# A change to a kernel

A Trainium2 kernel in Tile. Each change is traced through the code before it is run; then its result is given, and at the end why.

## The inputs

The reference program's inputs, by name, type and shape:

~~~text
L0_attn_x: float32 [16, 256, 128]
L0_attn_ln_g: float32 [128]
L0_attn_ln_b: float32 [128]
L0_attn_w_qkv: float32 [1024, 128]
L0_attn_w_out: float32 [128, 512]
L0_ffn_router_w: float32 [128, 8]
L0_ffn_router_b: float32 [8]
L0_ffn_sw1: float32 [128, 256]
L0_ffn_sb1: float32 [256]
L0_ffn_sw2: float32 [256, 128]
L0_ffn_sb2: float32 [128]
L0_ffn_rw1: float32 [8, 128, 256]
L0_ffn_rb1: float32 [8, 256]
L0_ffn_rw2: float32 [8, 256, 128]
L0_ffn_rb2: float32 [8, 128]
L1_attn_ln_w: float32 [128]
L1_attn_ln_b: float32 [128]
L1_attn_uv_w: float32 [640, 128]
L1_attn_uv_b: float32 [640]
L1_attn_gamma: float32 [2, 128]
L1_attn_beta: float32 [2, 128]
L1_attn_w: float32 [127]
L1_attn_o_w: float32 [128, 256]
L1_attn_o_b: float32 [128]
L1_ffn_gate_w: float32 [32, 128]
L1_ffn_gate_bias: float32 [32]
L1_ffn_expert_gate: float32 [32, 64, 128]
L1_ffn_expert_up: float32 [32, 64, 128]
L1_ffn_expert_down: float32 [32, 128, 64]
L1_ffn_shared_gate: float32 [128, 128]
L1_ffn_shared_up: float32 [128, 128]
L1_ffn_shared_down: float32 [128, 128]
~~~

## The kernel

This version passes the check below. Parts that the changes do not touch are left out, as marked.

~~~python
import math
from contextlib import ExitStack
import numpy as np
import concourse.bass as bass
import concourse.tile as tile
from concourse import mybir
from concourse.masks import make_identity
from concourse._compat import with_exitstack
F32 = mybir.dt.float32
I32 = mybir.dt.int32
U32 = mybir.dt.uint32
AF = mybir.ActivationFunctionType
ALU = mybir.AluOpType
AX = mybir.AxisListType
PSUM = bass.MemoryType.PSUM
P = 128
B, N, D = 16, 256, 128
T = B * N
G = 512
NG = T // G
NC = G // P
HEADS, DH = 8, 64
E0, H0 = 8, 256
E1, I1 = 32, 64
NGRP = 4
GE = E1 // NGRP
RT = 256
NT0 = 2 * T // RT + E0 - 1
W0 = 2 * H0 + 2
EPS = 1e-5
NEG = -3.4028234663852886e38
TAKEN = -(2.0 ** 127)
ROUTED = 2.5
VEC = {}
# ... lines 35 to 37 left out
NVEC = sum(k for _, k in VEC.values())
@with_exitstack
def two_layers(ctx: ExitStack, tc: tile.TileContext, a: dict, out: bass.AP):
    nc = tc.nc
    x_d = a["x"]
    const = ctx.enter_context(tc.tile_pool(name="const", bufs=1))
    keep = ctx.enter_context(tc.tile_pool(name="keep", bufs=NG))
    small = ctx.enter_context(tc.tile_pool(name="small", bufs=4))
    ps = ctx.enter_context(tc.tile_pool(name="ps", bufs=1, space=PSUM))
    rows = ctx.enter_context(tc.tile_pool(name="rows", bufs=2, space=bass.MemoryType.DRAM))
    banks = {"s": 2, "t": 2, "o": 1, "mm": 3}
    turn = [["mm"], 0]
    def bank(tag, name):
        return ps.tile([P, G], F32, tag=tag, name=name, bufs=banks[tag])
    def mm_tile(name):
        tags, n = turn
        turn[1] += 1
        return bank(tags[n % len(tags)], name)
    def acc_tile(name):
        return bank("t", name)
    def load(name, shape, src=None, eng=None, pool=const):
        t = pool.tile(shape, F32, tag=name, name=name)
        (eng or nc.scalar).dma_start(out=t, in_=a[name] if src is None else src)
        return t
    xs = []
    for g in range(NG):
        xg = const.tile([P, NC, D], F32, tag=f"x{g}", name=f"x{g}")
        xs.append(xg)
    x_r = x_d.rearrange("(g c p) d -> g p c d", p=P, c=NC)
    nc.sync.dma_start(out=xs[0], in_=x_r[0])
    vec = load("vec", [P, NVEC])
    first = ExitStack()
    w_a = first.enter_context(tc.tile_pool(name="w_a", bufs=1))
    wv = load("wv", [P, 512], pool=w_a)
    wqk = load("wqk", [P, 512], pool=w_a)
    wqks = load("wqks", [P, 512], pool=w_a)
    cosq = load("cosq", [P, N], pool=w_a, eng=nc.sync)
    sinq = load("sinq", [P, N], pool=w_a, eng=nc.sync)
    cosk = load("cosk", [P, N], pool=w_a, eng=nc.sync)
    sink = load("sink", [P, N], pool=w_a, eng=nc.sync)
    mask = load("mask", [P, 2, N], pool=w_a, eng=nc.sync)
    wo = load("wo", [P, 4, D], pool=w_a)
    rtw = load("rtw", [P, E0])
    rtb = load("rtb", [P, NC, E0], src=a["rtb"].partition_broadcast(P))
    tie0 = load("tie0", [P, E0 * E0], src=a["tie0"].partition_broadcast(P))
    for g in range(1, NG):
        nc.sync.dma_start(out=xs[g], in_=x_r[g])
    upper = load("upper", [P, P])
    steps = load("steps", [P, T // RT], src=a["steps"].partition_broadcast(P))
    tiles = load("tiles", [P, NT0], src=a["tiles"].partition_broadcast(P))
    sw1 = load("sw1", [P, H0])
    sw2 = load("sw2", [P, 2, D])
    rb2 = load("rb2", [E0, D])
    gtw = load("gtw", [P, E1])
    gtb = load("gtb", [P, NC, E1], src=a["gtb"].partition_broadcast(P))
    tieg = load("tieg", [P, NGRP * NGRP], src=a["tieg"].partition_broadcast(P))
    def col(name, i=0):
        at = VEC[name][0] + i
        return vec[:, at : at + 1]
    ident = const.tile([P, P], F32, tag="ident", name="ident")
    make_identity(nc, ident)
    mhalf = const.tile([P, NC], F32, tag="mhalf", name="mhalf")
    nc.gpsimd.memset(mhalf, -0.5)
    ones = const.tile([P, P], F32, tag="ones", name="ones")
    nc.gpsimd.memset(ones, 1.0)
    xn_all = w_a.tile([P, NG * NC, D], F32, tag="xn_all", name="xn_all")
    rk_all = const.tile([P, NG * NC, E0], F32, tag="rk_all", name="rk_all")
    pr_all = const.tile([P, NG * NC, E0], F32, tag="pr_all", name="pr_all")
    w0_all = const.tile([P, NG * NC, E0], F32, tag="w0_all", name="w0_all")
    slot_w = const.tile([P, 2, NG * NC], F32, tag="slot_w", name="slot_w")
    slot_at = const.tile([P, 2, NG * NC], U32, tag="slot_at", name="slot_at")
    tile_off = const.tile([P, NT0], I32, tag="tile_off", name="tile_off")
    x_rows = rows.tile([NT0 * RT, D], F32, tag="x_rows", name="x_rows", bufs=1)
    y_rows = rows.tile([NT0 * RT, D], F32, tag="y_rows", name="y_rows", bufs=1)
    def normalise(dst, src, name):
        st = small.tile([P, NC, 6], F32, tag="bst", name=f"bst_{name}")
        mv = small.tile([P, NC, 2], F32, tag="bmv", name=f"bmv_{name}")
        for c in range(NC):
            nc.vector.bn_stats(out=st[:, c, :], in_=src[:, c, :])
        for c in range(NC):
            nc.vector.bn_aggr(out=mv[:, c, :], in_=st[:, c, :])
        ve = small.tile([P, NC], F32, tag="bve", name=f"bve_{name}")
        nc.vector.tensor_scalar(ve, mv[:, :, 1], EPS, None, ALU.add)
        rs = small.tile([P, NC], F32, tag="brs", name=f"brs_{name}")
        nc.gpsimd.tensor_tensor(rs, ve, mhalf, ALU.pow)
        for c in range(NC):
            nc.vector.tensor_scalar(
                dst[:, c, :], src[:, c, :], mv[:, c, 0:1], rs[:, c : c + 1], ALU.subtract, ALU.mult
            )
        return mv[:, :, 1], rs
    def normalise_again(dst, src, var, rs, name):
        ve = small.tile([P, NC], F32, tag="bve2", name=f"bve2_{name}")
        nc.vector.tensor_tensor(ve, rs, rs, ALU.mult)
        nc.vector.tensor_tensor(ve, ve, var, ALU.mult)
        nc.vector.tensor_scalar(ve, ve, EPS, None, ALU.add)
        r2 = small.tile([P, NC], F32, tag="brs2", name=f"brs2_{name}")
        nc.gpsimd.tensor_tensor(r2, ve, mhalf, ALU.pow)
        for c in range(NC):
            nc.vector.tensor_scalar(dst[:, c, :], src[:, c, :], r2[:, c : c + 1], None, ALU.mult)
    def transposed(src, name):
        t = mm_tile(name)
        for c in range(NC):
            nc.tensor.transpose(t[:, c * P : (c + 1) * P], src[:, c, :], ident)
        return t
    def weights_transposed(w, n, pool, name):
        t = mm_tile(f"{name}_ps")
        for c in range(NC):
            nc.tensor.transpose(t[:n, c * P : (c + 1) * P], w[:, c, :], ident)
        s = pool.tile([n, G], F32, tag=name, name=name)
        nc.vector.tensor_copy(s, t[:n, :])
        return s
    def stored(wT, n, name):
        d = rows.tile([n, G], F32, tag=f"rows{n}", name=f"rows_{name}")
        nc.sync.dma_start(out=d, in_=wT)
        return d
    def before(rank, v, tie, n, name):
        v_o = v.unsqueeze(2).to_broadcast([P, NC, n, n])
        v_i = v.unsqueeze(3).to_broadcast([P, NC, n, n])
        gt = small.tile([P, NC, n, n], F32, tag=f"gt{n}", name=f"gt_{name}")
        eq = small.tile([P, NC, n, n], F32, tag=f"eq{n}", name=f"eq_{name}")
        nc.vector.tensor_tensor(gt, v_o, v_i, ALU.is_gt)
        nc.vector.tensor_tensor(eq, v_o, v_i, ALU.is_equal)
        nc.vector.tensor_tensor(
            eq.rearrange("p c i j -> p c (i j)"),
            eq.rearrange("p c i j -> p c (i j)"),
            tie.unsqueeze(1).to_broadcast([P, NC, n * n]),
            ALU.mult,
        )
        nc.vector.tensor_tensor(gt, gt, eq, ALU.add)
        nc.vector.tensor_reduce(rank, gt, AX.X, ALU.add)
    def route0(g, xnT):
        ps_r = mm_tile(f"rt_{g}")
        ps_r = ps_r[:, : NC * E0].rearrange("p (c e) -> p c e", e=E0)
        for c in range(NC):
            nc.tensor.matmul(ps_r[:, c, :], xnT[:, c * P : (c + 1) * P], rtw, start=True, stop=True)
        lg = small.tile([P, NC, E0], F32, tag="lg", name=f"lg_{g}")
        nc.vector.tensor_tensor(lg, ps_r, rtb, ALU.add)
        mx = small.tile([P, NC], F32, tag="rmx", name=f"rmx_{g}")
        nc.vector.tensor_reduce(mx, lg, AX.X, ALU.max)
        nc.vector.tensor_tensor(lg, lg, mx.unsqueeze(2).to_broadcast([P, NC, E0]), ALU.subtract)
        pr = pr_all[:, g * NC : (g + 1) * NC, :]
        nc.scalar.activation(pr, lg, AF.Exp)
        sm = small.tile([P, NC], F32, tag="rsm", name=f"rsm_{g}")
        nc.vector.tensor_reduce(sm, pr, AX.X, ALU.add)
        nc.vector.reciprocal(sm, sm)
        nc.vector.tensor_tensor(pr, pr, sm.unsqueeze(2).to_broadcast([P, NC, E0]), ALU.mult)
        before(rk_all[:, g * NC : (g + 1) * NC, :], pr, tie0, E0, f"r0_{g}")
    scattered = []
    def places0(wk):
        nch = NG * NC
        fl = lambda t: t.rearrange("p n e -> p (n e)")
        top, sel = (wk.tile([P, nch, E0], F32, tag=f"m{i}", name=f"m{i}", bufs=1) for i in range(2))
        nc.vector.tensor_scalar(fl(sel), fl(rk_all), 2.0, None, ALU.is_lt)
        nc.vector.tensor_scalar(fl(top), fl(rk_all), 0.0, None, ALU.is_equal)
        nc.vector.tensor_tensor(fl(w0_all), fl(sel), fl(pr_all), ALU.mult)
        acc = sel
        for i in range(5):
            k = 1 << i
            nxt = wk.tile([P, nch, E0], F32, tag=f"cum{i % 2}", name=f"cum{i}", bufs=1)
            nc.vector.tensor_copy(nxt[:, :k, :], acc[:, :k, :])
            nc.vector.tensor_tensor(nxt[:, k:, :], acc[:, k:, :], acc[:, : nch - k, :], ALU.add)
            acc = nxt
        ex = wk.tile([P, nch, E0], F32, tag="ex", name="ex", bufs=1)
        nc.vector.tensor_tensor(ex, acc, sel, ALU.subtract)
        pos_ps = mm_tile("pos_ps")[:, : nch * E0]
        nc.tensor.matmul(pos_ps, upper, fl(sel), start=True, stop=False)
        nc.tensor.matmul(pos_ps, ones, fl(ex), start=False, stop=True)
        cnt = mm_tile("cnt_ps")[:, :E0]
        nc.tensor.matmul(cnt, ones, acc[:, nch - 1, :], start=True, stop=True)
        ns = T // RT
        full = wk.tile([P, E0, ns], F32, tag="full", name="full", bufs=1)
        nc.vector.tensor_tensor(
            full, cnt.unsqueeze(2).to_broadcast([P, E0, ns]), steps.unsqueeze(1).to_broadcast([P, E0, ns]), ALU.is_gt
        )
        used = wk.tile([P, E0], F32, tag="used", name="used", bufs=1)
        nc.vector.tensor_reduce(used, full, AX.X, ALU.add)
        low = wk.tile([P, E0, E0], F32, tag="low", name="low", bufs=1)
        nc.vector.tensor_tensor(
            low, used.unsqueeze(1).to_broadcast([P, E0, E0]), tie0.rearrange("p (i j) -> p i j", j=E0), ALU.mult
        )
        begin = wk.tile([P, E0], F32, tag="begin", name="begin", bufs=1)
        nc.vector.tensor_reduce(begin, low, AX.X, ALU.add)
        row0 = wk.tile([P, E0], F32, tag="row0", name="row0", bufs=1)
        nc.vector.tensor_scalar(row0, begin, float(RT), None, ALU.mult)
        pos = wk.tile([P, nch, E0], F32, tag="pos", name="pos", bufs=1)
        nc.vector.tensor_tensor(
            pos, pos_ps.rearrange("p (n e) -> p n e", e=E0), row0.unsqueeze(1).to_broadcast([P, nch, E0]), ALU.add
        )
        nc.vector.tensor_tensor(fl(sel), fl(sel), fl(top), ALU.subtract)
        for s, m in enumerate((top, sel)):
            at = wk.tile([P, nch, E0], F32, tag="at", name=f"at{s}", bufs=1)
            nc.vector.tensor_tensor(at, m, pos, ALU.mult)
            atr = wk.tile([P, nch], F32, tag="atr", name=f"atr{s}", bufs=1)
            nc.vector.tensor_reduce(atr, at, AX.X, ALU.add)
            nc.vector.tensor_copy(slot_at[:, s, :], atr)
        for s, m in enumerate((top, sel)):
            nc.vector.tensor_tensor(m, m, pr_all, ALU.mult)
            nc.vector.tensor_reduce(slot_w[:, s, :], m, AX.X, ALU.add)
        le = wk.tile([P, NT0, E0], F32, tag="le", name="le", bufs=1)
        nc.vector.tensor_tensor(
            le, begin.unsqueeze(1).to_broadcast([P, NT0, E0]), tiles.unsqueeze(2).to_broadcast([P, NT0, E0]), ALU.is_le
        )
        ex_t = wk.tile([P, NT0], F32, tag="ex_t", name="ex_t", bufs=1)
        nc.vector.tensor_reduce(ex_t, le, AX.X, ALU.add)
        nc.vector.tensor_scalar(ex_t, ex_t, -1.0, None, ALU.add)
        off = wk.tile([P, NT0], F32, tag="off", name="off", bufs=1)
        nc.vector.tensor_scalar(off, ex_t, float(P), None, ALU.mult)
        nc.vector.tensor_copy(tile_off, off)
    def scatter0(chunks, behind):
        with tc.issue_after(behind.ins):
            for n in chunks:
                for s in range(2):
                    ins = nc.gpsimd.indirect_dma_start(
                        out=x_rows, out_offset=bass.IndirectOffsetOnAxis(ap=slot_at[:, s, n : n + 1], axis=0),
                        in_=xn_all[:, n, :], in_offset=None, bounds_check=NT0 * RT - 1, oob_is_err=True,
                    )
                    if scattered:
                        tc.declare_no_dep(ins.ins, group="places", reason="no two of them write the same row")
                    tc.add_to_no_dep_group("places", ins.ins)
                    scattered.append(ins)
    yTs, xnTs, again = [], [], {}
    with first as pa:
        wk = pa.enter_context(tc.tile_pool(name="wkA", bufs=2))
        gate = [None]
        def routed(g):
            with tc.issue_after(gate[0].ins) if gate[0] is not None else ExitStack():
                xn = xn_all[:, g * NC : (g + 1) * NC, :]
                again[g] = normalise(xn, xs[g], f"a{g}")
            t = transposed(xn, f"xnT_{g}")
            xnT = keep.tile([P, G], F32, tag="xnT", name=f"xnTs_{g}")
            nc.scalar.copy(xnT, t)
            route0(g, xnT)
            xnTs.append(xnT)
        xhTs0, vs, oTs, heads = {}, {}, {}, {}
        def prepare(g):
            xh = wk.tile([P, NC, D], F32, tag="xh", name=f"xh_{g}", bufs=1)
            normalise_again(xh, xn_all[:, g * NC : (g + 1) * NC, :], *again[g], f"b{g}")
            t = transposed(xh, f"xhT_{g}")
            xhT = wk.tile([P, G], F32, tag="xhT", name=f"xhTs_{g}")
            nc.scalar.activation(xhT, t, AF.Identity, bias=col("ln_b"), scale=col("ln_g"))
            xhTs0[g] = xhT
            vs[g] = wk.tile([P, NC, 512], F32, tag="v", name=f"v_{g}")
        def values(g, c):
            pv = mm_tile(f"pv_{g}_{c}")
            nc.tensor.matmul(pv, xhTs0[g][:, c * P : (c + 1) * P], wv, start=True, stop=True)
            nc.scalar.copy(vs[g][:, c, :], pv)
        def over(t):
            return t.unsqueeze(1).to_broadcast([P, 2, N])
        last_add = [None]
        def rotated(n):
            g, hp = divmod(n, 4)
            h = slice(hp * P, (hp + 1) * P)
            pq = mm_tile(f"pq_{g}_{hp}")
            nc.tensor.matmul(pq, wqk[:, h], xhTs0[g], start=True, stop=True)
            pw = mm_tile(f"pw_{g}_{hp}")
            nc.tensor.matmul(pw, wqks[:, h], xhTs0[g], start=True, stop=True)
            got = []
            for what, cs, sn in (("q", cosq, sinq), ("k", cosk, sink)):
                r = wk.tile([P, 2, N], F32, tag=f"rot{what}", name=f"{what}_{g}_{hp}", bufs=3)
                s = wk.tile([P, 2, N], F32, tag="rots", name=f"s{what}_{g}_{hp}", bufs=3)
                nc.vector.tensor_tensor(r, pq.rearrange("p (b n) -> p b n", n=N), over(cs), ALU.mult)
                nc.vector.tensor_tensor(s, pw.rearrange("p (b n) -> p b n", n=N), over(sn), ALU.mult)
                last_add[0] = nc.gpsimd.tensor_tensor(r, r, s, ALU.add)
                got.append(r)
            heads[n] = got
        def scores(s):
            q, k = heads[s // 2]
            b = s % 2
            pr = wk.tile([P, 2, 2, N], F32, tag="pr", name=f"p_{s}", bufs=4)
            mx = small.tile([P, 4], F32, tag="amx", name=f"mx_{s}")
            nm = small.tile([P, 4], F32, tag="anm", name=f"nm_{s}")
            sm = small.tile([P, 4], F32, tag="asm", name=f"sm_{s}")
            sp = [bank("s", f"s_{s}_{h}").rearrange("p (i j) -> p i j", j=N) for h in range(2)]
            for i in range(2):
                for h in range(2):
                    rows = slice(h * DH, (h + 1) * DH)
                    nc.tensor.matmul(
                        sp[h][:, i, :], q[rows, b, i * P : (i + 1) * P], k[rows, b, :], start=True, stop=True
                    )
            for h in range(2):
                for i in range(2):
                    nc.vector.tensor_tensor_reduce(
                        out=pr[:, h, i, :], in0=sp[h][:, i, :], in1=mask[:, i, :], scale=1.0, scalar=NEG,
                        op0=ALU.add, op1=ALU.max, accum_out=mx[:, 2 * h + i : 2 * h + i + 1],
                    )
                gate[0] = nc.vector.tensor_scalar(nm[:, 2 * h : 2 * h + 2], mx[:, 2 * h : 2 * h + 2], -1.0, None, ALU.mult)
            for h in range(2):
                for i in range(2):
                    row = pr[:, h, i, :]
                    n = 2 * h + i
                    nc.scalar.activation(
                        row, row, AF.Exp, bias=nm[:, n : n + 1], scale=1.0, accum_out=sm[:, n : n + 1]
                    )
            nc.vector.reciprocal(sm, sm)
            for h in range(2):
                for i in range(2):
                    row = pr[:, h, i, :]
                    nc.vector.tensor_scalar(row, row, sm[:, 2 * h + i : 2 * h + i + 1], None, ALU.mult)
            return pr
        def turned0(s, pr):
            pT = wk.tile([P, 2, 2, N], F32, tag="pT", name=f"pT_{s}")
            for h in range(2):
                tp = bank("t", f"t_{s}_{h}")
                for j in range(2):
                    for i in range(2):
                        at = j * N + i * P
                        nc.tensor.transpose(tp[:, at : at + P], pr[:, h, i, j * P : (j + 1) * P], ident)
                nc.scalar.copy(pT[:, h].rearrange("p j i -> p (j i)"), tp)
            return pT
        def attended(s, pT):
            g, (hp, b) = s // 8, divmod(s % 8, 2)
            if s % 8 == 0:
                oTs[g] = wk.tile([P, 4, G], F32, tag="oT", name=f"oT_{g}")
            op = bank("o", f"o_{s}")[:, :N]
            for j in range(2):
                for h in range(2):
                    nc.tensor.matmul(
                        op[h * DH : (h + 1) * DH, :],
                        vs[g][:, 2 * b + j, (2 * hp + h) * DH : (2 * hp + h + 1) * DH],
                        pT[:, h, j, :], start=(j == 0), stop=(j == 1),
                    )
            nc.scalar.copy(oTs[g][:, hp, b * N : (b + 1) * N], op)
        def project(g):
            oT = oTs.pop(g)
            yp = mm_tile(f"y0_{g}")
            for hp in range(4):
                nc.tensor.matmul(yp, wo[:, hp, :], oT[:, hp, :], start=(hp == 0), stop=(hp == 3))
            yT = keep.tile([P, G], F32, tag="yT", name=f"yT_{g}")
            nc.scalar.activation(yT, yp, AF.Identity, bias=col("sb2"))
            yTs.append(yT)
        NS = NG * 8
        state = {}
        with tc.manual_schedule(engines={mybir.EngineType.PE}):
            routed(0)
            prepare(0)
            rotated(0)
            for c in range(NC):
                values(0, c)
            for s in range(-2, NS):
                g, r = divmod(s, 8)
                if s >= 0:
                    pT = turned0(s, state.pop(s))
                if s + 2 < NS:
                    state[s + 2] = scores(s + 2)
                if s >= 0:
                    attended(s, pT)
                if s % 2 == 0 and s // 2 + 2 < NS // 2:
                    rotated(s // 2 + 2)
                if s < 0:
                    continue
                if r == 0 and g > 0:
                    project(g - 1)
                if r in (1, 4) and len(xnTs) < NG:
                    routed(len(xnTs))
                if r == 2 and g + 1 < NG:
                    prepare(g + 1)
                if r in (3, 5, 6, 7) and g + 1 < NG:
                    values(g + 1, (3, 5, 6, 7).index(r))
                if s == 8:
                    zero = w_a.tile([P, 2 * D], F32, tag="zero", name="zero")
                    with tc.issue_after(last_add[0].ins):
                        nc.gpsimd.memset(zero, 0.0)
                    x_r0 = x_rows.rearrange("(t p c) d -> p t (c d)", p=P, c=2)
                    nc.sync.dma_start(out=x_r0, in_=zero.unsqueeze(1).to_broadcast([P, NT0, 2 * D]))
                if s == 33:
                    places0(wk)
                if 40 <= s < 56 and s % 2 == 0:
                    at = 2 * (s - 40)
                    scatter0(range(at, at + 4), last_add[0])
            project(NG - 1)
    turn[0] = ["mm", "s", "mm", "o", "mm", "s"]
    late = ctx.enter_context(tc.tile_pool(name="late", bufs=1))
    spread = ctx.enter_context(tc.tile_pool(name="spread", bufs=4))
# ... lines 411 to 413 left out
    uvs = load("uvs", [P, P], pool=late, eng=nc.sync)
    vb = load("vb", [P, 256], src=a["vb"].partition_broadcast(P), pool=late, eng=nc.sync)
    cosr = load("cosr", [P, N], pool=late, eng=nc.sync)
    sinr = load("sinr", [P, N], pool=late, eng=nc.sync)
# ... lines 418 to 422 left out
    with ExitStack() as pb:
        wk = pb.enter_context(tc.tile_pool(name="wkB", bufs=2))
        def shared0(g):
            wT = weights_transposed(w0_all[:, g * NC : (g + 1) * NC], E0, wk, "wT0")
            yp = acc_tile(f"y1_{g}")
            nc.tensor.matmul(yp, rb2, wT, start=True, stop=False)
            for c in range(2):
                hp = mm_tile(f"hs_{g}_{c}")
                nc.tensor.matmul(hp, sw1[:, c * P : (c + 1) * P], xnTs[g], start=True, stop=True)
                h = wk.tile([P, G], F32, tag="hs", name=f"hss_{g}_{c}", bufs=4)
                nc.scalar.activation(h, hp, AF.Gelu, bias=col("sb1", c))
                nc.tensor.matmul(yp, sw2[:, c, :], h, start=False, stop=(c == 1))
            nc.vector.tensor_tensor(yTs[g], yTs[g], yp, ALU.add)
        xr = x_rows.rearrange("(t c p) d -> t p c d", p=P, c=2)
        yr = y_rows.rearrange("(t c p) d -> t p c d", p=P, c=2)
        offs = {}
        def fetched(t):
            if t % 8 == 0:
                n = min(8, NT0 - t)
                got = nc.values_load_multi_w_load_instructions(
                    tile_off[0:1, t : t + n], engines=[mybir.EngineType.SP], min_val=0, max_val=(E0 - 1) * P,
                    skip_runtime_bounds_check_because="a count of comparisons, from 0 to 7, times 128",
                )[1]
                for i in range(n):
                    offs[t + i] = got[i]
            we = wk.tile([P, W0], F32, tag="we", name=f"we_{t}", bufs=6)
            nc.sync.dma_start(out=we, in_=a["ex0"][bass.ds(offs[t], P), :])
            xt = wk.tile([P, 2, D], F32, tag="xt", name=f"xt_{t}", bufs=6)
            ins = nc.sync.dma_start(out=xt, in_=xr[t])
            for sc in scattered:
                tc.add_manual_dep(
# ... lines 454 to 457 left out
        def turned(t, we, xt):
            tp = mm_tile(f"xtT_{t}")[:, :RT]
            for c in range(2):
                nc.tensor.transpose(tp[:, c * P : (c + 1) * P], xt[:, c, :], ident)
            xT = wk.tile([P, RT], F32, tag="xT", name=f"xT_{t}", bufs=4)
            nc.vector.tensor_copy(xT, tp)
            return we, xT
        def hidden(t, we, xT):
            hp = mm_tile(f"h0_{t}").rearrange("p (c t) -> p c t", t=RT)
            h = wk.tile([P, 2, RT], F32, tag="h", name=f"h0s_{t}", bufs=4)
            for c in range(2):
                nc.tensor.matmul(hp[:, c, :], we[:, c * P : (c + 1) * P], xT, start=True, stop=True)
            for c in range(2):
                at = 2 * H0 + c
                nc.scalar.activation(h[:, c, :], hp[:, c, :], AF.Gelu, bias=we[:, at : at + 1])
            return we, h
        def down(t, we, h):
            yp = mm_tile(f"yr_{t}")[:, : 2 * D].rearrange("p (c d) -> p c d", d=D)
            for ch in range(2):
                for c in range(2):
                    nc.tensor.matmul(
                        yp[:, ch, :], h[:, c, ch * P : (ch + 1) * P], we[:, H0 + c * D : H0 + (c + 1) * D],
                        start=(c == 0), stop=(c == 1),
                    )
            y = wk.tile([P, 2, D], F32, tag="yt", name=f"yt_{t}", bufs=4)
            nc.vector.tensor_copy(y, yp)
            nc.sync.dma_start(out=yr[t], in_=y)
        for g in range(NG):
            shared0(g)
        stage = [fetched, turned, hidden, down]
        at = [0, 4, 5, 6]
        state = {}
        for t in range(NT0 + at[-1]):
            for f, d in zip(stage, at):
                i = t - d
                if 0 <= i < NT0:
                    state[i] = f(i, *state.get(i, ()))
        eg = load("eg", [P, E1 // 2, P], pool=late, eng=nc.sync)
        eu = load("eu", [P, E1 // 2, P], pool=late, eng=nc.sync)
        ed = load("ed", [P, E1 // 2, D], pool=late, eng=nc.sync)
    with ExitStack() as pc:
        wk = pc.enter_context(tc.tile_pool(name="wkC", bufs=2))
        xn1Ts, xhTs, scs = {}, {}, {}
        def finish0(g):
            yg = wk.tile([P, NC * 2, D], F32, tag="yg", name=f"yg_{g}", bufs=1)
            for c in range(NC):
                for s in range(2):
                    nc.gpsimd.indirect_dma_start(
                        out=yg[:, 2 * c + s, :], out_offset=None, in_=y_rows,
                        in_offset=bass.IndirectOffsetOnAxis(
                            ap=slot_at[:, s, g * NC + c : g * NC + c + 1], axis=0
                        ),
                        bounds_check=NT0 * RT - 1, oob_is_err=True,
                    )
            yield
            t = transposed(yTs[g].rearrange("p (c t) -> p c t", t=P), f"yt_{g}")
            nc.vector.tensor_tensor(xs[g], xs[g], t.rearrange("p (c d) -> p c d", d=D), ALU.add)
            for c in range(NC):
                for s in range(2):
                    nc.vector.scalar_tensor_tensor(
                        xs[g][:, c, :], yg[:, 2 * c + s, :], slot_w[:, s, g * NC + c : g * NC + c + 1],
                        xs[g][:, c, :], ALU.mult, ALU.add,
                    )
            yield
            xn = wk.tile([P, NC, D], F32, tag="xn", name=f"xn1_{g}")
            again = normalise(xn, xs[g], f"c{g}")
            nc.gpsimd.tensor_tensor(xs[g], xs[g], xn, ALU.add)
            t = transposed(xn, f"xn1T_{g}")
            xnT = wk.tile([P, G], F32, tag="xn1T", name=f"xn1Ts_{g}")
            nc.scalar.copy(xnT, t)
            xn1Ts[g] = xnT
            yield
            xh = wk.tile([P, NC, D], F32, tag="xh", name=f"xh1_{g}")
            normalise_again(xh, xn, *again, f"d{g}")
            t = transposed(xh, f"xh1T_{g}")
            xhT = wk.tile([P, G], F32, tag="xh1T", name=f"xh1Ts_{g}")
            nc.scalar.activation(xhT, t, AF.Identity, bias=col("ln_b1"), scale=col("ln_w1"))
            xhTs[g] = xhT
            yield
            gl = mm_tile(f"gl_{g}")
            for c in range(NC):
                nc.tensor.matmul(
                    gl[:, c * E1 : (c + 1) * E1], xnT[:, c * P : (c + 1) * P], gtw, start=True, stop=True
                )
            sc = wk.tile([P, NC, E1], F32, tag="sc", name=f"sc_{g}")
            nc.scalar.activation(sc.rearrange("p c e -> p (c e)"), gl[:, : NC * E1], AF.Sigmoid)
            scs[g] = sc
            yield
        def route1(g):
            sc = scs[g]
            ch = small.tile([P, NC, E1], F32, tag="ch", name=f"ch_{g}")
            nc.vector.tensor_tensor(ch, sc, gtb, ALU.add)
            t8 = small.tile([P, NC * NGRP, 8], F32, tag="t8", name=f"t8_{g}")
            chg = ch.rearrange("p c (q e) -> p (c q) e", e=GE)
            for n in range(NC * NGRP):
                nc.vector.max(out=t8[:, n, :], in_=chg[:, n, :])
            gs = small.tile([P, NC, NGRP], F32, tag="gsum", name=f"gs_{g}")
            nc.vector.tensor_tensor(gs.rearrange("p c q -> p (c q)"), t8[:, :, 0], t8[:, :, 1], ALU.add)
            rk = small.tile([P, NC, NGRP], F32, tag="grk", name=f"grk_{g}")
            before(rk, gs, tieg, NGRP, f"r1_{g}")
            nc.vector.tensor_scalar(rk, rk, 2.0, None, ALU.is_lt)
            nc.vector.tensor_tensor(
                chg, chg, rk.rearrange("p c q -> p (c q)").unsqueeze(2).to_broadcast([P, NC * NGRP, GE]), ALU.mult
            )
            nc.vector.tensor_scalar(ch, ch, 0.0, None, ALU.add)
            m8 = small.tile([P, NC, 8], F32, tag="m8", name=f"m8_{g}")
            rp = small.tile([P, NC, E1], F32, tag="rp", name=f"rp_{g}")
# ... lines 565 to 570 left out
            w = small.tile([P, NC, E1], F32, tag="w1", name=f"w1_{g}")
            nc.vector.scalar_tensor_tensor(w, rp, TAKEN, sc, ALU.is_equal, ALU.mult)
            sm = small.tile([P, NC], F32, tag="wsm", name=f"wsm_{g}")
# ... lines 574 to 581 left out
            for q in range(E1 // 4):
                bc = spread.tile([P, 2, G], F32, tag="bc", name=f"bc1_{g}_{q}")
# ... lines 584 to 590 left out
        def gau(g, zp):
            xhT = xhTs[g]
            u = wk.tile([P, 2, G], F32, tag="u", name=f"u_{g}", bufs=1)
            base = []
            for what, w, b in (("b", uvb, col("bb")), ("s", uvs, col("bsb"))):
                pb_ = mm_tile(f"pb{what}_{g}")
                nc.tensor.matmul(pb_, w, xhT, start=True, stop=True)
                t = wk.tile([P, G], F32, tag=f"base{what}", name=f"base{what}_{g}", bufs=1)
                nc.scalar.activation(t, pb_, AF.Silu, bias=b)
                base.append(t)
            v = wk.tile([P, NC, 256], F32, tag="v1", name=f"v1_{g}")
# ... lines 602 to 614 left out
            for n in range(2):
                r = wk.tile([P, 2, N], F32, tag=f"r1{n}", name=f"r1{n}_{g}")
                s = wk.tile([P, 2, N], F32, tag="r1s", name=f"r1s{n}_{g}")
# ... lines 618 to 625 left out
            gated = wk.tile([P, 2, G], F32, tag="gated", name=f"gated_{g}")
            yield
            kerns = []
            for b in range(2):
# ... lines 630 to 634 left out
                kn = wk.tile([P, 2, N], F32, tag="kn", name=f"kn_{g}_{b}")
# ... lines 636 to 656 left out
        def finish1(g, zp):
            z = wk.tile([P, G], F32, tag="z", name=f"z_{g}", bufs=1)
            nc.scalar.activation(z, zp, AF.Identity, bias=col("ob"))
            t = transposed(z.rearrange("p (c t) -> p c t", t=P), f"zt_{g}")
            o = wk.tile([P, NC, D], F32, tag="o", name=f"out_{g}")
            nc.vector.tensor_tensor(o, xs[g], t.rearrange("p (c d) -> p c d", d=D), ALU.add)
            nc.sync.dma_start(out=out.rearrange("(g c p) d -> g p c d", p=P, c=NC)[g], in_=o)
        last = None
        for _ in finish0(0):
            pass
        wT = None
        for g in range(NG):
# ... lines 669 to 678 left out
            for n in range(-1, E1 // 2):
# ... lines 680 to 684 left out
                h = wk.tile([P, G], F32, tag="h1", name=f"h1_{g}_{n}", bufs=4)
# ... lines 686 to 706 left out
def _tables():
# ... lines 708 to 713 left out
    scale = sbase[None, :] ** ((t[:, None] - 192.0) / 64.0)
    def rows(m):
        return np.ascontiguousarray(np.tile(m.T, (4, 1)).astype(f))
# ... lines 717 to 727 left out
    c["cosr"] = np.tile(np.cos(ang).T, (2, 1)).astype(f)
# ... lines 729 to 734 left out
def _laid_out(v):
# ... lines 736 to 743 left out
    d["rtb"] = np.tile(v["L0_ffn_router_b"], (NC, 1))
# ... lines 745 to 751 left out
    def swap(m):
        return np.concatenate([m[64:], m[:64]])
# ... lines 754 to 762 left out
    d["gtb"] = np.tile(v["L1_ffn_gate_bias"], (NC, 1))
    for n, src in (("eg", "expert_gate"), ("eu", "expert_up")):
# ... lines 765 to 768 left out
    ga, be = v["L1_attn_gamma"], v["L1_attn_beta"]
# ... lines 770 to 778 left out
def kernel(**inputs):
# ... lines 780 to 784 left out
    for name, m in arrays.items():
        given[f"in_{name}_dram"] = m
        args[name] = nc.dram_tensor(f"in_{name}_dram", m.shape, mybir.dt.from_np(m.dtype), kind="ExternalInput").ap()
    got = nc.dram_tensor("out_0_dram", (T, D), F32, kind="ExternalOutput").ap()
# ... lines 789 to 793 left out
~~~

## The check

Each version is built for the chip and then run in the instruction-level simulator with its race detector on. The run must end, and the outputs must be finite and agree with the reference within bounds. A version can fail by a data race, a semaphore race, a deadlock, NaN or inf, wrong values, a read of memory that it has not written, or a refusal by the build. The simulator fills memory that was never written with NaN and refuses most reads of bytes that still belong to an earlier tile. Tile gives a tile its slot at its first write; tiles of one tag take their slots in the order in which the code first writes them, while other ready work may be reordered; a deadlock over slots is found when the kernel is built.

## Change 1, to the kernel above

~~~diff
--- before.py
+++ after.py
@@ -101,6 +101,7 @@
     ones = const.tile([P, P], F32, tag="ones", name="ones")
     nc.gpsimd.memset(ones, 1.0)
     xn_all = w_a.tile([P, NG * NC, D], F32, tag="xn_all", name="xn_all")
+    r2_all = const.tile([P, NG, NC], F32, tag="r2_all", name="r2_all")
     rk_all = const.tile([P, NG * NC, E0], F32, tag="rk_all", name="rk_all")
     pr_all = const.tile([P, NG * NC, E0], F32, tag="pr_all", name="pr_all")
     w0_all = const.tile([P, NG * NC, E0], F32, tag="w0_all", name="w0_all")
@@ -125,13 +126,13 @@
                 dst[:, c, :], src[:, c, :], mv[:, c, 0:1], rs[:, c : c + 1], ALU.subtract, ALU.mult
             )
         return mv[:, :, 1], rs
-    def normalise_again(dst, src, var, rs, name):
+    def again(r2, var, rs, name):
         ve = small.tile([P, NC], F32, tag="bve2", name=f"bve2_{name}")
         nc.vector.tensor_tensor(ve, rs, rs, ALU.mult)
         nc.vector.tensor_tensor(ve, ve, var, ALU.mult)
         nc.vector.tensor_scalar(ve, ve, EPS, None, ALU.add)
-        r2 = small.tile([P, NC], F32, tag="brs2", name=f"brs2_{name}")
         nc.gpsimd.tensor_tensor(r2, ve, mhalf, ALU.pow)
+    def scaled(dst, src, r2):
         for c in range(NC):
             nc.vector.tensor_scalar(dst[:, c, :], src[:, c, :], r2[:, c : c + 1], None, ALU.mult)
     def transposed(src, name):
@@ -153,8 +154,8 @@
     def before(rank, v, tie, n, name):
         v_o = v.unsqueeze(2).to_broadcast([P, NC, n, n])
         v_i = v.unsqueeze(3).to_broadcast([P, NC, n, n])
-        gt = small.tile([P, NC, n, n], F32, tag=f"gt{n}", name=f"gt_{name}")
-        eq = small.tile([P, NC, n, n], F32, tag=f"eq{n}", name=f"eq_{name}")
+        gt = small.tile([P, NC, n, n], F32, tag=f"gt{n}", name=f"gt_{name}", bufs=2)
+        eq = small.tile([P, NC, n, n], F32, tag=f"eq{n}", name=f"eq_{name}", bufs=2)
         nc.vector.tensor_tensor(gt, v_o, v_i, ALU.is_gt)
         nc.vector.tensor_tensor(eq, v_o, v_i, ALU.is_equal)
         nc.vector.tensor_tensor(
@@ -170,6 +171,7 @@
         ps_r = ps_r[:, : NC * E0].rearrange("p (c e) -> p c e", e=E0)
         for c in range(NC):
             nc.tensor.matmul(ps_r[:, c, :], xnT[:, c * P : (c + 1) * P], rtw, start=True, stop=True)
+        yield
         lg = small.tile([P, NC, E0], F32, tag="lg", name=f"lg_{g}")
         nc.vector.tensor_tensor(lg, ps_r, rtb, ALU.add)
         mx = small.tile([P, NC], F32, tag="rmx", name=f"rmx_{g}")
@@ -177,11 +179,13 @@
         nc.vector.tensor_tensor(lg, lg, mx.unsqueeze(2).to_broadcast([P, NC, E0]), ALU.subtract)
         pr = pr_all[:, g * NC : (g + 1) * NC, :]
         nc.scalar.activation(pr, lg, AF.Exp)
+        yield
         sm = small.tile([P, NC], F32, tag="rsm", name=f"rsm_{g}")
         nc.vector.tensor_reduce(sm, pr, AX.X, ALU.add)
         nc.vector.reciprocal(sm, sm)
         nc.vector.tensor_tensor(pr, pr, sm.unsqueeze(2).to_broadcast([P, NC, E0]), ALU.mult)
         before(rk_all[:, g * NC : (g + 1) * NC, :], pr, tie0, E0, f"r0_{g}")
+        yield
     scattered = []
     def places0(wk):
         nch = NG * NC
@@ -243,47 +247,47 @@
         off = wk.tile([P, NT0], F32, tag="off", name="off", bufs=1)
         nc.vector.tensor_scalar(off, ex_t, float(P), None, ALU.mult)
         nc.vector.tensor_copy(tile_off, off)
-    def scatter0(chunks, behind):
-        with tc.issue_after(behind.ins):
-            for n in chunks:
-                for s in range(2):
-                    ins = nc.gpsimd.indirect_dma_start(
-                        out=x_rows, out_offset=bass.IndirectOffsetOnAxis(ap=slot_at[:, s, n : n + 1], axis=0),
-                        in_=xn_all[:, n, :], in_offset=None, bounds_check=NT0 * RT - 1, oob_is_err=True,
-                    )
-                    if scattered:
-                        tc.declare_no_dep(ins.ins, group="places", reason="no two of them write the same row")
-                    tc.add_to_no_dep_group("places", ins.ins)
-                    scattered.append(ins)
-    yTs, xnTs, again = [], [], {}
+    def scatter0(n):
+        for s in range(2):
+            ins = nc.gpsimd.indirect_dma_start(
+                out=x_rows, out_offset=bass.IndirectOffsetOnAxis(ap=slot_at[:, s, n : n + 1], axis=0),
+                in_=xn_all[:, n, :], in_offset=None, bounds_check=NT0 * RT - 1, oob_is_err=True,
+            )
+            if scattered:
+                tc.declare_no_dep(ins.ins, group="places", reason="no two of them write the same row")
+            tc.add_to_no_dep_group("places", ins.ins)
+            scattered.append(ins)
+    yTs, xnTs = [], []
     with first as pa:
         wk = pa.enter_context(tc.tile_pool(name="wkA", bufs=2))
-        gate = [None]
         def routed(g):
-            with tc.issue_after(gate[0].ins) if gate[0] is not None else ExitStack():
-                xn = xn_all[:, g * NC : (g + 1) * NC, :]
-                again[g] = normalise(xn, xs[g], f"a{g}")
+            xn = xn_all[:, g * NC : (g + 1) * NC, :]
+            again(r2_all[:, g, :], *normalise(xn, xs[g], f"a{g}"), f"b{g}")
+            yield
             t = transposed(xn, f"xnT_{g}")
             xnT = keep.tile([P, G], F32, tag="xnT", name=f"xnTs_{g}")
             nc.scalar.copy(xnT, t)
-            route0(g, xnT)
             xnTs.append(xnT)
+            yield
+            yield from route0(g, xnT)
         xhTs0, vs, oTs, heads = {}, {}, {}, {}
         def prepare(g):
-            xh = wk.tile([P, NC, D], F32, tag="xh", name=f"xh_{g}", bufs=1)
-            normalise_again(xh, xn_all[:, g * NC : (g + 1) * NC, :], *again[g], f"b{g}")
+            xh = wk.tile([P, NC, D], F32, tag="xh", name=f"xh_{g}")
+            scaled(xh, xn_all[:, g * NC : (g + 1) * NC, :], r2_all[:, g, :])
+            yield
             t = transposed(xh, f"xhT_{g}")
             xhT = wk.tile([P, G], F32, tag="xhT", name=f"xhTs_{g}")
             nc.scalar.activation(xhT, t, AF.Identity, bias=col("ln_b"), scale=col("ln_g"))
             xhTs0[g] = xhT
             vs[g] = wk.tile([P, NC, 512], F32, tag="v", name=f"v_{g}")
+            yield
         def values(g, c):
             pv = mm_tile(f"pv_{g}_{c}")
             nc.tensor.matmul(pv, xhTs0[g][:, c * P : (c + 1) * P], wv, start=True, stop=True)
-            nc.scalar.copy(vs[g][:, c, :], pv)
+            later.append(lambda: nc.scalar.copy(vs[g][:, c, :], pv))
         def over(t):
             return t.unsqueeze(1).to_broadcast([P, 2, N])
-        last_add = [None]
+        later, turning = [], []
         def rotated(n):
             g, hp = divmod(n, 4)
             h = slice(hp * P, (hp + 1) * P)
@@ -291,22 +295,21 @@
             nc.tensor.matmul(pq, wqk[:, h], xhTs0[g], start=True, stop=True)
             pw = mm_tile(f"pw_{g}_{hp}")
             nc.tensor.matmul(pw, wqks[:, h], xhTs0[g], start=True, stop=True)
-            got = []
-            for what, cs, sn in (("q", cosq, sinq), ("k", cosk, sink)):
+            heads[n] = got = []
+            def half(what, cs, sn):
                 r = wk.tile([P, 2, N], F32, tag=f"rot{what}", name=f"{what}_{g}_{hp}", bufs=3)
                 s = wk.tile([P, 2, N], F32, tag="rots", name=f"s{what}_{g}_{hp}", bufs=3)
                 nc.vector.tensor_tensor(r, pq.rearrange("p (b n) -> p b n", n=N), over(cs), ALU.mult)
                 nc.vector.tensor_tensor(s, pw.rearrange("p (b n) -> p b n", n=N), over(sn), ALU.mult)
-                last_add[0] = nc.gpsimd.tensor_tensor(r, r, s, ALU.add)
+                nc.gpsimd.tensor_tensor(r, r, s, ALU.add)
                 got.append(r)
-            heads[n] = got
+            turning.extend((lambda: half("q", cosq, sinq), lambda: half("k", cosk, sink)))
         def scores(s):
             q, k = heads[s // 2]
             b = s % 2
-            pr = wk.tile([P, 2, 2, N], F32, tag="pr", name=f"p_{s}", bufs=4)
+            pr = wk.tile([P, 2, 2, N], F32, tag="pr", name=f"p_{s}", bufs=3)
             mx = small.tile([P, 4], F32, tag="amx", name=f"mx_{s}")
             nm = small.tile([P, 4], F32, tag="anm", name=f"nm_{s}")
-            sm = small.tile([P, 4], F32, tag="asm", name=f"sm_{s}")
             sp = [bank("s", f"s_{s}_{h}").rearrange("p (i j) -> p i j", j=N) for h in range(2)]
             for i in range(2):
                 for h in range(2):
@@ -320,29 +323,35 @@
                         out=pr[:, h, i, :], in0=sp[h][:, i, :], in1=mask[:, i, :], scale=1.0, scalar=NEG,
                         op0=ALU.add, op1=ALU.max, accum_out=mx[:, 2 * h + i : 2 * h + i + 1],
                     )
-                gate[0] = nc.vector.tensor_scalar(nm[:, 2 * h : 2 * h + 2], mx[:, 2 * h : 2 * h + 2], -1.0, None, ALU.mult)
-            for h in range(2):
-                for i in range(2):
-                    row = pr[:, h, i, :]
-                    n = 2 * h + i
-                    nc.scalar.activation(
-                        row, row, AF.Exp, bias=nm[:, n : n + 1], scale=1.0, accum_out=sm[:, n : n + 1]
-                    )
+                nc.vector.tensor_scalar(nm[:, 2 * h : 2 * h + 2], mx[:, 2 * h : 2 * h + 2], -1.0, None, ALU.mult)
+            return pr, nm
+        def exponentials(s, pr, nm):
+            sm = small.tile([P, 4], F32, tag="asm", name=f"sm_{s}")
+            for n in range(4):
+                row = pr[:, n // 2, n % 2, :]
+                nc.scalar.activation(
+                    row, row, AF.Exp, bias=nm[:, n : n + 1], scale=1.0, accum_out=sm[:, n : n + 1]
+                )
+            return sm
+        def divided(s, pr, sm):
             nc.vector.reciprocal(sm, sm)
-            for h in range(2):
-                for i in range(2):
-                    row = pr[:, h, i, :]
-                    nc.vector.tensor_scalar(row, row, sm[:, 2 * h + i : 2 * h + i + 1], None, ALU.mult)
-            return pr
+            for n in range(4):
+                row = pr[:, n // 2, n % 2, :]
+                nc.vector.tensor_scalar(row, row, sm[:, n : n + 1], None, ALU.mult)
         def turned0(s, pr):
-            pT = wk.tile([P, 2, 2, N], F32, tag="pT", name=f"pT_{s}")
+            tps = []
             for h in range(2):
                 tp = bank("t", f"t_{s}_{h}")
                 for j in range(2):
                     for i in range(2):
                         at = j * N + i * P
                         nc.tensor.transpose(tp[:, at : at + P], pr[:, h, i, j * P : (j + 1) * P], ident)
-                nc.scalar.copy(pT[:, h].rearrange("p j i -> p (j i)"), tp)
+                tps.append(tp)
+            return tps
+        def evicted(s, tps):
+            pT = wk.tile([P, 2, 2, N], F32, tag="pT", name=f"pT_{s}")
+            for h in range(2):
+                nc.scalar.copy(pT[:, h].rearrange("p j i -> p (j i)"), tps[h])
             return pT
         def attended(s, pT):
             g, (hp, b) = s // 8, divmod(s % 8, 2)
@@ -366,44 +375,77 @@
             nc.scalar.activation(yT, yp, AF.Identity, bias=col("sb2"))
             yTs.append(yT)
         NS = NG * 8
-        state = {}
-        with tc.manual_schedule(engines={mybir.EngineType.PE}):
-            routed(0)
-            prepare(0)
+        sc, pTs, sms = {}, {}, {}
+        order = mybir.EngineType
+        with tc.manual_schedule(engines={order.PE, order.DVE, order.Activation, order.Pool}):
+            routing = {g: routed(g) for g in range(NG)}
+            preparing = {g: prepare(g) for g in range(NG)}
+            def step(gens, g, n=1):
+                if 0 <= g < NG:
+                    for _ in range(n):
+                        next(gens[g], None)
+            step(routing, 0)
+            step(preparing, 0, 2)
             rotated(0)
+            for f in turning:
+                f()
+            turning.clear()
+            step(routing, 0, 2)
+            step(routing, 1)
+            step(preparing, 1)
             for c in range(NC):
                 values(0, c)
-            for s in range(-2, NS):
+            for f in later:
+                f()
+            later.clear()
+            step(routing, 0, 2)
+            step(routing, 1)
+            rotated(1)
+            for s in range(-2, NS + 1):
                 g, r = divmod(s, 8)
-                if s >= 0:
-                    pT = turned0(s, state.pop(s))
+                if 0 <= s < NS:
+                    tps = turned0(s, sc.pop(s)[0])
+                if 0 <= s + 1 < NS:
+                    sms[s + 1] = exponentials(s + 1, *sc[s + 1])
+                if 0 <= s < NS:
+                    pTs[s] = evicted(s, tps)
+                for f in later:
+                    f()
+                later.clear()
+                if turning:
+                    turning.pop(0)()
                 if s + 2 < NS:
-                    state[s + 2] = scores(s + 2)
-                if s >= 0:
-                    attended(s, pT)
-                if s % 2 == 0 and s // 2 + 2 < NS // 2:
-                    rotated(s // 2 + 2)
+                    sc[s + 2] = scores(s + 2)
+                if s >= 1:
+                    attended(s - 1, pTs.pop(s - 1))
+                if turning:
+                    turning.pop(0)()
+                if 0 <= s + 1 < NS:
+                    divided(s + 1, sc[s + 1][0], sms.pop(s + 1))
+                if s % 2 and 2 <= (s + 5) // 2 < NS // 2:
+                    rotated((s + 5) // 2)
                 if s < 0:
+                    step(routing, 1, 2)
                     continue
-                if r == 0 and g > 0:
+                if r == 0:
+                    step(preparing, g + 1)
+                if r == 2 and g:
                     project(g - 1)
-                if r in (1, 4) and len(xnTs) < NG:
-                    routed(len(xnTs))
-                if r == 2 and g + 1 < NG:
-                    prepare(g + 1)
-                if r in (3, 5, 6, 7) and g + 1 < NG:
-                    values(g + 1, (3, 5, 6, 7).index(r))
-                if s == 8:
+                if r in (4, 6) and g + 1 < NG:
+                    values(g + 1, r - 4)
+                    values(g + 1, r - 3)
+                if r == 6:
+                    step(preparing, g + 2)
+                step(routing, 2 * g + 2 + r // 4, (1, 1, 1, 2)[r % 4])
+                if s == 10:
                     zero = w_a.tile([P, 2 * D], F32, tag="zero", name="zero")
-                    with tc.issue_after(last_add[0].ins):
-                        nc.gpsimd.memset(zero, 0.0)
+                    nc.gpsimd.memset(zero, 0.0)
                     x_r0 = x_rows.rearrange("(t p c) d -> p t (c d)", p=P, c=2)
                     nc.sync.dma_start(out=x_r0, in_=zero.unsqueeze(1).to_broadcast([P, NT0, 2 * D]))
-                if s == 33:
+                if s == 29:
                     places0(wk)
-                if 40 <= s < 56 and s % 2 == 0:
-                    at = 2 * (s - 40)
-                    scatter0(range(at, at + 4), last_add[0])
+                if 30 <= s < 62:
+                    scatter0(s - 30)
             project(NG - 1)
     turn[0] = ["mm", "s", "mm", "o", "mm", "s"]
     late = ctx.enter_context(tc.tile_pool(name="late", bufs=1))
@@ -520,7 +562,8 @@
                     )
             yield
             xn = wk.tile([P, NC, D], F32, tag="xn", name=f"xn1_{g}")
-            again = normalise(xn, xs[g], f"c{g}")
+            r2 = small.tile([P, NC], F32, tag="brs2", name=f"brs2_{g}")
+            again(r2, *normalise(xn, xs[g], f"c{g}"), f"d{g}")
             nc.gpsimd.tensor_tensor(xs[g], xs[g], xn, ALU.add)
             t = transposed(xn, f"xn1T_{g}")
             xnT = wk.tile([P, G], F32, tag="xn1T", name=f"xn1Ts_{g}")
@@ -528,7 +571,7 @@
             xn1Ts[g] = xnT
             yield
             xh = wk.tile([P, NC, D], F32, tag="xh", name=f"xh1_{g}")
-            normalise_again(xh, xn, *again, f"d{g}")
+            scaled(xh, xn, r2)
             t = transposed(xh, f"xh1T_{g}")
             xhT = wk.tile([P, G], F32, tag="xh1T", name=f"xh1Ts_{g}")
             nc.scalar.activation(xhT, t, AF.Identity, bias=col("ln_b1"), scale=col("ln_w1"))
~~~

### Trace

1. Hunks in order.
- `r2_all` [P, 8, 4], new in `const`.
- `normalise_again` splits into `again` (writes a given `r2`) and `scaled`.
- `gt`/`eq` go to `bufs=2`.
- `route0`, `routed` and `prepare` become generators of 3, 5 and 2 segments; `xh` gets 2 slots.
- `scatter0` takes one chunk; `gate` and `last_add` go, with their NoSync issue edges.
- `values` defers its ScalarE copy to `later`; `rotated` defers its halves to `turning`.
- `scores`/`turned0` split into five stages; `pr` has `bufs=3`.
- The schedule pins PE, DVE, Activation and Pool to code order; PSUM tags `mm` 3, `s` 2, `t` 2, `o` 1 are unchanged.
- `finish0` uses `again`/`scaled` with tag `brs2`.

2. Names. The dict `again` is removed, and so is the local `again =` in `finish0`, so the function resolves. Its arguments are r2, var, rs, name, matching `normalise`'s `return mv[:, :, 1], rs`. The arithmetic is unchanged. `r2_all[:, g, :]` is a [P, 4] SBUF output, legal for GpSimd. `sc` in the outer scope is rebound later by `for sc in scattered` only inside `fetched`, as a local. `r2` in `finish0` is read two segments later, with 4 slots.

3. Segments of `routed`: R1 normalise and `again`; R2 transposes (an `mm` tile, ScalarE copy at once); R3 router matmuls into `ps_r` (`mm`, reader deferred); R4 `lg` reads `ps_r`, Exp; R5 softmax and rank. `prepare`: P1 `scaled`; P2 transposes, `xhT`. With four queues in code order, a deadlock needs a tile whose slot is freed only by a reader written later in the code. With three `mm` slots the question is: are three `mm` tiles ever still waiting for unwritten readers when a fourth is first written?

4. Prologue. R1(0), P1(0), P2(0). `rotated(0)` takes `pq`, `pw`, and both halves run at once. R2(0), R3(0) leave `ps_r` of group 0 pending. R1(1) and P1(1) take no `mm`. Then:
`for c in range(NC): values(0, c)`, followed by `for f in later: f()`.
Each `values` does `pv = mm_tile(...)`, a matmul, and `later.append(lambda: nc.scalar.copy(vs[g][:, c, :], pv))`.
- `pv_0_0` takes the second slot, `pv_0_1` the third.
- `pv_0_2` needs a release of `ps_r`, `pv_0_0` or `pv_0_1`, whose readers all come later in the code.

Being later in the code is not yet a cycle; the per-engine queues decide.

5. Queues at that point. The PE queue is ..., rt_0 matmuls, pv0, pv1, pv2, pv3, then R2(1) transposes, then `rotated(1)`. The reader of `ps_r` is `nc.vector.tensor_tensor(lg, ps_r, rtb, ALU.add)` in R4(0). Ahead of it on DVE stand only R1(1) and P1(1), which need `xs[1]` and Pool pows, not PE. It runs and frees `ps_r`. The ScalarE queue is xhT_0, the xnT_0 copy, copy pv0..pv3, then Exp of R4(0). Copy pv0 needs only matmul pv0 and a fresh `v` slot. So pv0 and pv1 free themselves without pv2, and pv2 and pv3 proceed. R2(1) gets a slot after further copies. No cycle exists, and the rule of step 3 becomes: the freeing reader must not sit behind anything that depends on the blocked PE write.

6. s=-2. `turning` holds the halves of head pair 1. q(1) is popped, `scores(0)` reads `heads[0]`, k(1) is popped. `step(routing, 1, 2)` runs R3 and R4 of group 1. At s=-1: exponentials(0), scores(1), divided(0), `rotated(2)` (since (−1+5)//2=2), R5(1), plus one spent `next`. At s=0 both halves of pair 2 run. `scores(2)` needs `heads[1]`, complete since s=-2. In general `rotated(n)` runs at s=2n−5, its halves at 2n−4, and its first use is `scores(2n)` at 2n−2, so `got` has two entries.

7. `xhTs0`. `rotated(4)` at s=3 needs `xhTs0[1]`. P1(1) ran in the prologue and P2(1) at s=0. P1(2) runs at s=6, P2(2) at s=8, `rotated(8)` at s=11. The last is `rotated(31)` at s=57. `xhT` has 2 slots: `xhT_2` at s=8 replaces `xhT_0`, last read by `rotated(3)` at s=1. P1(g+2) at s=8g+6 needs R1 of that group: group 2 at s=0, group 3 at s=4, group 7 at s=20 against 46. All are written first.

8. `mm` in steady state.
- s=0: P2(1).
- s=1: pq3, pw3 pending, then R2(2) takes the third slot with an immediate copy.
- s=2: the halves free pq/pw; `project`; R3 pending.
- s=3: pq, pw, with `ps_r` the third; R4 follows.
- s=4: halves; pv, pv pending.
- s=5: `later` is flushed at the top; pq, pw; R2.
- s=6: halves; pv, pv; R3, so three are pending.
- s=7: the flush frees two; pq, pw; R4 frees `ps_r`.

The count never exceeds three. `places0` at s=29 comes after pq17, pw17 and takes `pos_ps` (third) and `cnt_ps` (fourth).

9. s=29 followed through. `cnt_ps` needs a release of pq17, pw17 or `pos_ps`.
- pq17 and pw17 are read by both halves, popped at s=30, on DVE.
- `pos_ps` is read by `nc.vector.tensor_tensor(pos, pos_ps..., row0...)`, which needs `row0` ← `begin` ← `used` ← `full`, and `full` reads `cnt`.
- `full` is on DVE at s=29, ahead of the s=30 halves in the pinned order.

Is either slot already free? In s=29 the order is the pops of `turning` (empty, as pair 16 was consumed at s=28), then `if s % 2 and 2 <= (s + 5) // 2 < NS // 2: rotated(17)`, then `step(routing, 9, 1)` (no-op), then `places0(wk)`. r=5, so no other `mm` use intervenes. PE blocks at the `cnt` matmul for a slot; DVE blocks at `full` for `cnt`; the halves that would free pq17/pw17 stand behind `full`; the `pos` add depends on `full` by data. This is a closed cycle. The earlier version read pq/pw inside `rotated` and left DVE free to reorder.

10. Remaining places.
- `rk_all`: group 7 finishes R5 at s=23, before s=29.
- `pr`: `scores(s+2)` follows `turned0(s)`, so at most 3 are live.
- `v`: `vs[2]` is first written at s=13, after `attended(7)` at s=8.
- `vs[1]` chunks 0,1 are copied at s=5 and 2,3 at s=7, before `attended(8)` at s=9.
- `rotq`/`rotk`: pair n is written at 2n−4, pair n−3 is last read at 2n−7; three slots suffice.
- `oT`: `project(g-1)` at r=2 follows `attended(8g-1)` at r=0.
- Scatters cover chunks 0..31. The first one, outside the no-dep declaration, keeps its edge to the zero fill; the later ones drop edges only within the group.
- Space shifts by about −2 KiB in `wkA` and falls in `small`.
- Parts of `fetched`, `route1` and `gau` are left out; nothing here rests on them.

11. Weighing. The prologue's over-subscription of `mm` resolves through ScalarE. The one at s=29 does not: three slots are held by pq17, pw17 and `pos_ps`, and every reader that frees them sits behind the DVE instruction that needs `cnt_ps`. It holds on every schedule that keeps DVE in code order, and a slot deadlock is found at build, before any race or value could appear. The forecast is a deadlock.

Verdict before the run: it deadlocks (chance of passing: 7 in 100).

### Result

The version deadlocked.

~~~text
DeadlockException: Deadlock detected!
Tile cnt_ps_2340 (needed by I-2341, InstMatmult from kernel.py::210) is waiting for a slot of tag 'mm' of pool 'ps' (bufs=3); all of that tag's slots are held by pos_ps_2337, pq_4_1_2311, pw_4_1_2313.
If the tiles on a line above must be live at the same time, raise bufs= for their tag or give some of them another tag.
  line 832, in kernel: with tile.TileContext(nc) as tc:
~~~

## Trying a fix

Step 9 found it: `cnt_ps` waits for a slot of `mm` (3) held by `pos_ps`, `pq_4_1` and `pw_4_1`, the last two from `rotated(17)`. At s=29 `places0` must come before that call, when no `mm` tile is pending, so two slots suffice.

~~~diff
--- before.py
+++ after.py
@@ -423,4 +423,6 @@
                 if 0 <= s + 1 < NS:
                     divided(s + 1, sc[s + 1][0], sms.pop(s + 1))
+                if s == 29:
+                    places0(wk)
                 if s % 2 and 2 <= (s + 5) // 2 < NS // 2:
                     rotated((s + 5) // 2)
@@ -443,6 +445,4 @@
                     x_r0 = x_rows.rearrange("(t p c) d -> p t (c d)", p=P, c=2)
                     nc.sync.dma_start(out=x_r0, in_=zero.unsqueeze(1).to_broadcast([P, NT0, 2 * D]))
-                if s == 29:
-                    places0(wk)
                 if 30 <= s < 62:
                     scatter0(s - 30)
~~~

At s=29 `later` was flushed and `turning` is empty, so `pos_ps` and `cnt_ps` take two free slots. `full` then runs, and `pq_4_1` takes the third slot. `pw_4_1` reuses one whose DVE reader depends on nothing later. No tag or space total grows, and `places0` still precedes `scatter0(0)`. The remaining risk is a race or a lifetime fault after s=29 that the deadlock hid. Chance of passing: 86 in 100.

The patched version passed the check.

The run confirms the order: no slot cycle, race or wrong value is left for the check; the patched version was not run on a chip. The patch cures the fault. It gives up only the matmuls of `rotated(17)` ahead of those of `places0`. "must come before that call" is too strong: inside `places0`, taking `cnt_ps` and writing `full` before `pos_ps` is another place by the code, untested.

## Why change 1 failed

The rule comes from the message and the code: a fourth tile of a three-slot tag gets a slot only when all the readers of one holder have finished, so at least one holder must have no reader that stands behind an instruction that needs the fourth tile.

The tile code of `places0` is unchanged. The earlier kernel was protected because `rotated` wrote the readers of `pq` and `pw` at once, so that they stood ahead of `places0` in the code; besides, only PE was pinned.

On a chip. The build stops while the instructions are being ordered, so no program exists and nothing reaches a chip.

The trace in hindsight. Step 9 decided it, naming the three holders and the waiter before the run.

- Step 2 is false in "read two segments later": one `yield` separates `again(r2, ...)` from `scaled(xh, xn, r2)`, so it is one segment.
- Step 8 lists "`project`" at s=2; `if r == 2 and g` is false there, and the first `project` is at s=10.

Neither affects the cycle. The patched version keeps the prologue, which supports step 5's finding that the four `values` calls resolve through ScalarE. Step 10's remark on which edges the scatters keep rested on a guess about `declare_no_dep`. The trace named no second fault, and the run showed none.

To carry over. When the readers of a tag's tiles are written later than the tiles and the reading engine keeps code order, count the pending tiles of that tag wherever a new one is first written, one-off calls in a loop included. Where all slots are held, check that at least one holder has no reader queued behind an instruction that needs the new tile.
